# A change to a kernel

A Trainium2 kernel in Tile. Each change is traced through the code before it is run; then its result is given, and at the end why.

## The inputs

From the reference program:

~~~python
kernel_name = 'mk_adaln_ffn_d2_seqx_r4_bd91c2'
~~~

The reference program's inputs, by name, type and shape:

~~~text
x: float32 [128, 64, 1024]
cond_128: float32 [128, 128]
fside_S_0: float32 [64]
L0_cond_W0: float32 [128, 128]
L0_cond_b0: float32 [128]
L0_cond_W1: float32 [128, 128]
L0_cond_b1: float32 [128]
L0_cond_W2: float32 [128, 8]
L0_cond_b2: float32 [8]
L0_cond_weight: float32 [8, 64, 64, 1]
L0_cond_bias_k: float32 [8, 64]
L0_ffn_W_base: float32 [1024, 1024]
L0_ffn_b_base: float32 [1024]
L0_ffn_W_gate: float32 [8, 1024]
L0_ffn_W_thr: float32 [1, 1024]
L0_ffn_b_thr: float32 [1]
L0_ffn_A: float32 [8, 16, 1024]
L0_ffn_B: float32 [8, 1024, 16]
L1_cond_weight: float32 [64, 16, 9]
L1_cond_c_weight: float32 [64, 128]
L1_ffn_gate_w: float32 [8, 1024]
L1_ffn_base_w: float32 [1024, 1024]
L1_ffn_base_b: float32 [1024]
L1_ffn_lora_A: float32 [8, 16, 1024]
L1_ffn_lora_B: float32 [8, 1024, 16]
~~~

## The kernel

This version passes the check below. Parts that the changes do not touch are left out, as marked.

~~~python
# ... lines 1 to 3 stand in the diff
from concourse import mybir
from concourse.masks import make_identity
# ... lines 6 to 11 stand in the diff
AX = mybir.AxisListType
PSUM = bass.MemoryType.PSUM
DRAM = bass.MemoryType.DRAM
P = 128
H = 1024
KC = H // P
KH = KC // 2
NBLK = 64
NSUP = NBLK // 2
E = 8
ER = 128
NG = ER + 10
CUT = {
# ... lines 25 to 27 left out
NR = 292
NCOL = 2 * 290 + 2 * 292
PIECE = 73
@with_exitstack
def two_layers(
    ctx: ExitStack,
    tc: tile.TileContext,
# ... lines 35 to 41 stand in the diff
    lb0: bass.AP,
    toep: bass.AP,
    w1a: bass.AP,
    w1b: bass.AP,
    bias1: bass.AP,
    lb1: bass.AP,
    out: bass.AP,
):
    nc = tc.nc
# ... lines 51 to 56 stand in the diff
    res = ctx.enter_context(tc.tile_pool(name="res", bufs=2))
    ps_m = ctx.enter_context(tc.tile_pool(name="ps_m", bufs=2, space=PSUM))
    ps_c = ctx.enter_context(tc.tile_pool(name="ps_c", bufs=6, space=PSUM))
    def psm(name):
# ... lines 61 to 85 stand in the diff
            (0, P), (P, 2 * P), (2 * P, 3 * P), (3 * P, 3 * P + E), (3 * P + E, 3 * P + E + 64),
            (3 * P + E + 64, 3 * P + E + 65), (3 * P + E + 65, 3 * P + E + 66),
# ... lines 88 to 94 stand in the diff
    nc.gpsimd.iota(iota, pattern=[[1, E]], base=0, channel_multiplier=0, allow_small_or_imprecise_dtypes=True)
    diag = const.tile([P, 8, P], F32, name="diag", tag="toep")
    nc.gpsimd.memset(diag[:, 0:4], 0.0)
    nbthr = const.tile([P, 1], F32, name="nbthr")
    nc.vector.tensor_scalar_mul(nbthr, bthr_sb, -1.0)
    def xtile(name, slot):
        return xin.tile([P, 8 * (P + 1)], F32, name=name, tag=f"x{slot}")
    def load_x(i):
        t = xtile(f"x_{i}", i // 2 % 2)
        nc.sync.dma_start(out=t[:, 0:H], in_=x[i])
        return t[:, 0:H]
    def split(t, raw, c):
        nc.scalar.copy(t[:, 0, c], raw)
        nc.vector.tensor_sub(t[:, 1, c], raw, t[:, 0, c].bitcast(F32))
    class Weights:
        SUMS = {5: (0, 1), 6: (3, 5), 7: (3, 0), 4: (2, 6)}
# ... lines 111 to 160 stand in the diff
            self.w = {
                (g, p): dram.tile([P, 2, KH * CUT[g][0]], F32, name=f"wd{g}{p}") for g in "ab" for p in (4, 5, 6, 7)
            }
            self.queue = []
            self.pair = 3
            self.steps = self.all()
        def slot(self, i, k=1):
            v = self.room[:, i * PIECE : (i + k) * PIECE]
            return v if k == 1 else v.rearrange("p (k c) -> p k c", k=k)
        def later(self, out, in_):
            self.queue.append((out, in_))
        def split(self, s, dst, c0, m):
            i = self.pair
            self.pair = 8 - i
            hi, lo = self.slot(i)[:, 0:m], self.slot(i + 1)[:, 0:m]
            nc.vector.tensor_copy(hi.bitcast(FR), s)
            nc.vector.tensor_sub(lo.bitcast(FR), s, hi)
            self.later(dst[:, :, c0 : c0 + m], self.slot(i, 2)[:, :, 0:m])
        def all(self):
            units = [(W, c) for W in (W1a, W1b) for c in range(0, KH * W.n, PIECE)]
            def load(i, u, q):
                if u < len(units):
                    W, c = units[u]
                    m = min(PIECE, KH * W.n - c)
                    self.later(self.slot(i)[:, 0:m], W.src[:, q, c : c + m])
            for i in range(3):
                load(i, 0, i)
            yield
            yield
            for u, (W, c) in enumerate(units):
                m = min(PIECE, KH * W.n - c)
                s0, s1, s2 = (self.slot(i)[:, 0:m] for i in range(3))
                nc.gpsimd.tensor_sub(s0, s1, s0)
                yield
                self.split(s0, self.w[W.g, 5], c, m)
                nc.gpsimd.tensor_sub(s1, s2, s1)
                nc.gpsimd.tensor_sub(s0, s2, s0)
                load(2, u, 3)
                yield
                self.split(s1, self.w[W.g, 7], c, m)
                load(1, u + 1, 1)
                yield
                self.split(s0, self.w[W.g, 6], c, m)
                nc.gpsimd.tensor_sub(s2, s2, s0)
                load(0, u + 1, 0)
                yield
                self.split(s2, self.w[W.g, 4], c, m)
                load(2, u + 1, 2)
                yield
        def step(self):
            for out_, in_ in self.queue:
# ... lines 212 to 219 stand in the diff
        nc.scalar.dma_start(out=t, in_=src.partition_broadcast(P))
        return t
    order = tc.manual_schedule()
    order.__enter__()
    def spin(name, n):
        t = psc(name)
        for _ in range(n):
            nc.tensor.matmul(t, lhsT=warm[:, 0:P], rhs=warm, start=True, stop=True)
    W0a = Weights(w0a, 0, "a")
# ... lines 229 to 312 stand in the diff
        def __init__(self, name):
            self.name = name
            self.op = {}
# ... lines 316 to 324 stand in the diff
            nc.scalar.copy(h, self.t[p])
            l = half.tile([P, KH, P], FR, name=f"l{p}_{self.name}", tag="l" + p)
            nc.vector.tensor_sub(l, self.t[p], h.bitcast(F32))
            self.op[p] = (h, l)
        def s1(self, eng=nc.gpsimd):
            self.new("S1")
            eng.tensor_add(self.t["S1"], self.t["A21"], self.t["A22"])
        def s2(self):
            self.t["S2"] = t = self.t["A11"]
            nc.vector.tensor_sub(t, self.t["S1"], t)
        def s3(self):
            self.t["S3"] = t = self.t["A21"]
            nc.vector.tensor_sub(t, self.t["A11"], t)
# ... lines 338 to 366 stand in the diff
        wt = w[p]
        for k in range(KH):
            for m, (lhs, rhs) in enumerate(((h, 0), (h, 1), (l, 0))):
                nc.tensor.matmul(
                    ps[:, 0:n], lhsT=lhs[:, k], rhs=wt[:, rhs, k],
                    start=first and k == 0 and m == 0, stop=k == KH - 1 and m == 2,
                    skip_group_check=not first,
                )
    class Nothing:
        def __getattr__(self, name):
            return lambda *_: None
    class Pair:
        def __init__(self, src, layer, Wa, Wb, B, gating):
            self.name = src.name
            self.src = src
            self.W, self.B = {"a": Wa, "b": Wb}, B
            self.gating = gating
            self.bank = {}
            self.r = {}
            self.hw = {}
# ... lines 387 to 392 left out
        def rtile(self, g, what, bufs=1):
# ... lines 394 to 398 left out
        def part(self, g, what):
            n = CUT[g][0]
            nc.vector.tensor_add(self.rtile(g, what), self.bank[g + "Y"][:, 0:n], self.r[g + "p1"][:, 0:n])
# ... lines 402 to 433 left out
        def moe(self, g, b):
            t, d = {"X": (0, 0), "Z": (0, 1), "V": (1, 0), "Y": (1, 1)}[b]
            n, _, off = CUT[g]
# ... lines 437 to 444 left out
        def add_resid(self, eng, dst, g, t, d, other=None):
# ... lines 446 to 453 left out
        def done(self, g, b):
# ... lines 455 to 457 left out
            if b == "X":
                self.rtile(g, "c11", 2)
                dst = self.r[g + "c11"]
                self.add_resid(nc.vector, dst, g, 0, 0, self.bank[g + "X"])
            else:
                dst = src = self.r[g + {"Z": "r1", "V": "r2", "Y": "p1"}[b]]
                if g + b == "bZ":
                    self.rtile(g, "c11", 2)
                    dst = self.r[g + "c11"]
                nc.vector.tensor_add(dst[:, o:m], self.bank[g + b][:, o:m], src[:, o:m])
            self.src.store(t, c0, c1, dst[:, o:m])
    def pieces(v, row, c0, c1):
        _, nrow, width = v.shape
# ... lines 471 to 485 left out
    def gate0(nm, g):
# ... lines 487 to 497 left out
        ad = small.tile([P, E], F32, name=f"ad_{nm}", tag="ad")
        nc.vector.tensor_scalar(ad, ex, er, th, ALU.mult, ALU.subtract)
        nc.vector.tensor_scalar_max(ad, ad, 0.0)
        ws = small.tile([P, 1], F32, name=f"ws_{nm}", tag="ws")
        nc.vector.tensor_reduce(ws, ad, AX.X, ALU.add)
        wz = small.tile([P, 1], F32, name=f"wz_{nm}", tag="wz")
        nc.vector.scalar_tensor_tensor(wz, ws, 0.0, ws, ALU.is_equal, ALU.add)
        nc.vector.reciprocal(wz, wz)
        w = small.tile([P, E], F32, name=f"w_{nm}", tag="wt")
        nc.vector.tensor_scalar(w, ad, wz, 2.0, ALU.mult, ALU.mult)
        return w
    class Source0(Tokens):
        def __init__(self, j):
            super().__init__(f"a{j}")
            self.rows = aggb
            self.j = j
            self.x = {}
            self.ab = {}
        def loads(self, after=None):
            for t in (1, 0):
                i = 2 * self.j + t
                self.x[t] = load_x(i)
            self.mixing()
# ... lines 521 to 529 stand in the diff
        def block(self, t, n):
            p = (("A11", "A12"), ("A21", "A22"))[t][n]
            self.new(p)
            m = psm(f"mx_{self.name}_{t}_{n}")
            xt = self.x[t]
            dg = diag[:, 2 * (self.j % 2) + t, :]
            for q in range(KH):
                k = KH * n + q
                nc.tensor.matmul(
                    m[:, q * P : (q + 1) * P], lhsT=xt[:, k * P : (k + 1) * P], rhs=dg, start=True, stop=True
                )
            nc.vector.tensor_add(
                self.t[p],
                m.rearrange("p (k c) -> p k c", k=KH),
                self.ab[t].unsqueeze(1).to_broadcast([P, KH, P]),
            )
        def plus(self, t):
            nc.gpsimd.tensor_add(self.x[t], self.x[t], bias0_sb)
# ... lines 548 to 556 left out
    def gate1(nm, g):
# ... lines 558 to 574 left out
        nc.vector.scalar_tensor_tensor(
            o2, iota, ix[:, 1:2], w2.to_broadcast([P, E]), ALU.is_equal, ALU.mult
        )
        w = small.tile([P, E], F32, name=f"w_{nm}", tag="wt")
        nc.vector.tensor_add(w, o1, o2)
        return w
    class Source1(Tokens):
        def __init__(self, j):
            super().__init__(f"b{j}")
            self.rows = ctxb
            self.j = j
            self.x = {}
            self.ab = {}
            self.r = {}
        def loads(self):
            for t in (1, 0):
                i = 2 * self.j + t
                xf = xtile(f"xc_{i}", 0)
                xc = xf.rearrange("p (s t) -> p s t", s=8)
                nc.gpsimd.memset(xc[0:64, :, 0:1], 0.0)
                nc.gpsimd.memset(xc[64:128, :, P : P + 1], 0.0)
                v = x1[i].rearrange("(g c) s t -> s c g t", c=16)
                for s in range(8):
# ... lines 598 to 603 stand in the diff
            for t in (0, 1):
                i = 2 * self.j + t
                r = xtile(f"xr_{i}", 1)
                rv = r[:, 0:H].rearrange("p (s t) -> p s t", s=8)
                nc.sync.dma_start(out=rv[:, 4:8], in_=x1[i][:, 0:4])
                nc.sync.dma_start(out=rv[:, 0:4], in_=x1[i][:, 4:8])
                self.r[t] = r[:, 0:H]
        def residual_plus(self):
            for t in (0, 1):
                nc.gpsimd.tensor_add(self.r[t], self.r[t], bias1_sb)
        def block(self, t, n):
            lo_, hi_ = (("A11", "A12"), ("A21", "A22"))[t]
            if n == 0:
                self.new(lo_)
                self.new(hi_)
            m = psm(f"cv_{self.name}_{t}_{n}")
            xc = self.x[t]
            for g in range(4):
                for j in range(2):
                    nc.tensor.matmul(
                        m[:, g * P : (g + 1) * P],
                        lhsT=xc[:, 4 * n + g, j : j + P],
                        rhs=toep_sb[:, g, j, :],
                        start=j == 0,
                        stop=j == 1,
                    )
            mv = m.rearrange("p (g q o) -> p g q o", g=4, q=8)
            bv = self.ab[t][:, 64 * n : 64 * n + 64].rearrange("p (g o) -> p g o", g=4).unsqueeze(2)
            for q0, p in ((0, lo_), (KH, hi_)):
                nc.vector.tensor_add(
                    self.t[p][:, :, 64 * n : 64 * n + 64].rearrange("p q (g o) -> p g q o", g=4),
                    mv[:, :, q0 : q0 + KH],
                    bv.to_broadcast([P, 4, KH, 16]),
                )
        def resid(self, t, c0, c1):
# ... lines 639 to 656 stand in the diff
        pr.prod("a", 6)
        pr.part("a", "r1")
        at("a6")
        pr.prod("a", 2)
        pr.gate(0)
        pr.src.residual_plus()
        at("a2")
        pr.prod("a", 7)
        pr.part("a", "r2")
        pr.rest("a")
        at("a7")
        pr.prod("a", 5)
        pr.both("a")
        at("a5")
        pr.prod("a", 4)
        pr.turn(0)
        pr.gate(1)
# ... lines 674 to 681 stand in the diff
        pr.prod("b", 4)
        nxt.block(1, 0)
        nxt.block(1, 1)
        nxt.load_ab(0)
        pr.turn(1)
        at("b4")
        pr.prod("b", 1)
        pr.keep("b")
        nxt.s1()
        nxt.parts("A22")
        for b in "VY":
            pr.moe("a", b)
            pr.done("a", b)
        at("b1")
        pr.prod("b", 6)
        pr.part("b", "r1")
        pr.rest("b")
        nxt.block(0, 0)
        nxt.block(0, 1)
        nxt.plus(1)
        at("b6")
        pr.prod("b", 2)
        nxt.parts("A11")
        nxt.s3()
        nxt.s2()
        at("b2")
        pr.prod("b", 7)
        pr.part("b", "r2")
        nxt.parts("S2")
        at("b7")
        pr.prod("b", 5)
        pr.both("b")
        nxt.plus(0)
        nxt.parts("A12")
        for b in "XV":
            pr.moe("b", b)
            pr.done("b", b)
        nxt.s4()
        at("b5")
        pr.prod("b", 3)
        nxt.parts("S3")
        for b in "YZ":
            pr.moe("b", b)
            pr.done("b", b)
        nxt.parts("S1")
        nxt.parts("S4")
# ... lines 728 to 872 stand in the diff
        src = nxt
    order.__exit__(None, None, None)
def _layout(a):
    import numpy as np
    f = {k: np.asarray(v) for k, v in a.items()}
    perm = np.arange(H).reshape(P, 8)[:, [4, 5, 6, 7, 0, 1, 2, 3]].T.reshape(-1)
    major = np.arange(H).reshape(P, 8).T.reshape(-1)
    def weights(base, low, gates, order, rows):
        bt = base.T[:, order]
        head = np.zeros((H, NG), np.float32)
        head[:, 0:ER] = low.reshape(ER, H).T
        n = ER
        for g in gates:
            head[:, n : n + g.shape[0]] = g.T
            n += g.shape[0]
        res = []
        for g in "ab":
            n, halves, _ = CUT[g]
            q = np.zeros((2, 2, P, KH, n), np.float32)
            for d, (o, c0, c1) in enumerate(halves):
                w = np.zeros((H, n), np.float32)
                if o:
# ... lines 895 to 904 stand in the diff
        for n, halves, off in CUT.values():
            for d, (o, c0, c1) in enumerate(halves):
                res[:, off + d * n + o : off + d * n + o + c1 - c0] = bt[:, c0:c1]
        return res
    w0 = weights(
        f["L0_ffn_W_base"], f["L0_ffn_A"], [f["L0_ffn_W_gate"], f["L0_ffn_W_thr"]], perm,
        lambda w: w.reshape(2, KH, P, -1).transpose(0, 2, 1, 3),
    )
    ident = np.arange(H)
    w1 = weights(
        f["L1_ffn_base_w"], f["L1_ffn_lora_A"], [f["L1_ffn_gate_w"]], ident,
        lambda w: w.reshape(P, 2, KH, -1).transpose(1, 0, 2, 3),
    )
    mw = f["L0_cond_weight"][..., 0]
    cw = f["L1_cond_weight"].reshape(4, 16, 16, 9)
    toep = np.zeros((8, 16, 4, 2, 8, 16), np.float32)
    for s in range(8):
        for j in range(2):
            for p in range(8):
                k = 8 * j + s - p
                if 0 <= k <= 8:
                    toep[s, :, :, j, p, :] = cw[:, :, :, k].transpose(2, 0, 1)
    d = {
        "x": f["x"].reshape(NBLK, P, H),
        "chain": np.concatenate(
            [
                f["cond_128"].T, f["L0_cond_W0"], f["L0_cond_W1"], f["L0_cond_W2"], f["L1_cond_c_weight"].T,
                f["L0_cond_b0"].reshape(P, 1), f["L0_cond_b1"].reshape(P, 1),
            ],
# ... lines 934 to 947 stand in the diff
    return {k: np.ascontiguousarray(v) for k, v in d.items()}
def kernel(**inputs):
    import concourse.bacc as bacc
    from concourse.bass_utils import run_bass_kernel_spmd as run
    nc = bacc.Bacc("TRN2", target_bir_lowering=False, num_devices=1)
    arrays, args = {}, []
    for name, a in _layout(inputs).items():
        arrays[f"in_{name}"] = a
        args.append(nc.dram_tensor(f"in_{name}", a.shape, mybir.dt.from_np(a.dtype), kind="ExternalInput").ap())
    args.append(nc.dram_tensor("out_0", (NBLK, P, H), F32, kind="ExternalOutput").ap())
    with tile.TileContext(nc) as tc:
        two_layers(tc, *args)
    r = run(nc, [arrays], core_ids=[0])
    return r.results[0]["out_0"].reshape(P, 64, H)
~~~

## The check

Each version is built for the chip and then run in the instruction-level simulator with its race detector on. The run must end, and the outputs must be finite and agree with the reference within bounds. A version can fail by a data race, a semaphore race, a deadlock, NaN or inf, wrong values, a read of memory that it has not written, or a refusal by the build. The simulator fills memory that was never written with NaN and refuses most reads of bytes that still belong to an earlier tile. Tile gives a tile its slot at its first write; tiles of one tag take their slots in the order in which the code first writes them, while other ready work may be reordered; a deadlock over slots is found when the kernel is built.

## Change 1, to the kernel above

~~~diff
--- before.py
+++ after.py
@@ -1,3 +1,4 @@
+import itertools
 from contextlib import ExitStack
 import concourse.bass as bass
 import concourse.tile as tile
@@ -6,6 +7,7 @@
 from concourse._compat import with_exitstack
 F32 = mybir.dt.float32
 FR = mybir.dt.float32r
+BF = mybir.dt.bfloat16
 U32 = mybir.dt.uint32
 AF = mybir.ActivationFunctionType
 ALU = mybir.AluOpType
@@ -35,7 +37,9 @@
     x: bass.AP,
     chain: bass.AP,
     rows: bass.AP,
-    mixwb: bass.AP,
+    mixi: bass.AP,
+    mixw: bass.AP,
+    mixb: bass.AP,
     w0a: bass.AP,
     w0b: bass.AP,
     bias0: bass.AP,
@@ -51,6 +55,7 @@
     const = ctx.enter_context(tc.tile_pool(name="const", bufs=1))
     dram = ctx.enter_context(tc.tile_pool(name="dram", bufs=1, space=DRAM))
     wa_pool = ctx.enter_context(tc.tile_pool(name="wa", bufs=1))
+    wb_pool = ctx.enter_context(tc.tile_pool(name="wb", bufs=1))
     xin = ctx.enter_context(tc.tile_pool(name="xin", bufs=2))
     half = ctx.enter_context(tc.tile_pool(name="half", bufs=1))
     small = ctx.enter_context(tc.tile_pool(name="small", bufs=2))
@@ -61,25 +66,35 @@
         return ps_m.tile([P, 512], F32, name=name, tag="m")
     def psc(name):
         return ps_c.tile([P, 512], F32, name=name, tag="c")
-    start = tc.tile_pool(name="start", bufs=1)
-    startup = start.__enter__()
-    warm = startup.tile([P, 512], mybir.dt.bfloat16, name="warm")
+    def room(pool, tag):
+        return pool.tile([P, 2, KH * CUT[tag[1]][0]], F32, name=f"room_{tag}_{next(serial)}", tag=tag)
+    serial = itertools.count()
+    warm = res.tile([P, 512], BF, name="warm", tag="c11", bufs=2)
     nc.vector.memset(warm, 0.0)
-    hot = startup.tile([P, 1], F32, name="hot")
+    scratch = const.tile([P, 2 * NCOL], F32, name="scratch", tag="lora")
+    taken = 0
+    def take(n):
+        nonlocal taken
+        taken += n
+        return scratch[:, taken - n : taken]
+    hot = take(1)
     nc.scalar.activation(hot, warm[:, 0:1], AF.Gelu)
-    chain_sb = startup.tile([P, 3 * P + E + 64 + 2], F32, name="chain_sb")
+    chain_sb = take(3 * P + E + 64 + 2)
     nc.sync.dma_start(out=chain_sb, in_=chain)
-    mixwb_sb = startup.tile([P, 64 * 65], F32, name="mixwb_sb")
-    nc.gpsimd.memset(mixwb_sb[:, 0 : 32 * 65], 0.0)
-    nc.vector.memset(mixwb_sb[:, 32 * 65 :], 0.0)
-    for q in range(4):
-        nc.sync.dma_start(out=mixwb_sb[0:E, q * 1040 : (q + 1) * 1040], in_=mixwb[:, q * 1040 : (q + 1) * 1040])
-    attT = startup.tile([P, P], F32, name="attT")
-    nc.vector.memset(attT, 0.0)
-    rows_sb = startup.tile([P, E + 64], F32, name="rows_sb")
+    rows_sb = take(E + 64)
     nc.scalar.dma_start(out=rows_sb, in_=rows[0 : E + 64].partition_broadcast(P))
     bthr_sb = const.tile([P, 1], F32, name="bthr_sb")
     nc.scalar.dma_start(out=bthr_sb, in_=rows[E + 64 :].partition_broadcast(P))
+    mixi_sb = take(E * 64)
+    nc.sync.dma_start(out=mixi_sb, in_=mixi)
+    mix_room = room(wb_pool, "wb2").rearrange("p a c -> p (a c)")[:, 0:2048].rearrange("p (a c) -> p a c", a=4)
+    mixw_sb, agg = mix_room[:, 0:2], mix_room[:, 2:4]
+    nc.gpsimd.memset(mixw_sb, 0.0)
+    mixb_sb = take(64)
+    nc.vector.memset(mixb_sb, 0.0)
+    nc.sync.dma_start(out=mixb_sb[0:E], in_=mixb)
+    attT = take(P)
+    nc.vector.memset(attT, 0.0)
     cond_sb, cW0_sb, cW1_sb, cW2_sb, cwT_sb, cb0_sb, cb1_sb = (
         chain_sb[:, c0:c1]
         for c0, c1 in (
@@ -88,7 +103,6 @@
         )
     )
     cb2_sb, fs_sb = rows_sb[:, 0:E], rows_sb[:, E : E + 64]
-    mixw_sb, mixb_sb = mixwb_sb[:, 0 : 64 * 64], mixwb_sb[:, 64 * 64 :]
     ident = const.tile([P, P], F32, name="ident")
     make_identity(nc, ident)
     iota = const.tile([P, E], F32, name="iota")
@@ -111,50 +125,45 @@
         def __init__(self, src, layer, g):
             self.src, self.layer, self.g = src, layer, g
             self.n = CUT[g][0]
+            self.pool = wa_pool if g == "a" else wb_pool
             self.w = {}
             self.raw = {}
         def __getitem__(self, p):
             return self.w[p]
-        def alloc(self, pool, ps=range(1, 8)):
-            for p in ps:
-                self.w[p] = pool.tile(
-                    [P, 2, KH, self.n], FR, name=f"w{self.layer}{self.g}{p}", tag=f"w{self.g}{p}"
-                )
-        def load(self, ks, room, q0=0):
-            nq = room.shape[2]
-            for i, k in enumerate(ks):
-                nc.sync.dma_start(out=room[:, i], in_=self.src[k][:, q0 : q0 + nq])
-            for q in range(nq):
-                self.raw[(1, 0, 3, 2)[q0 + q], ks] = room[:, :, q]
-        def sum(self, p, ks, room=None, eng=nc.gpsimd):
+        def alloc(self, p):
+            self.w[p] = self.pool.tile(
+                [P, 2, KH, self.n], FR, name=f"w{self.layer}{self.g}{p}", tag=f"w{self.g}{p}"
+            )
+        def view(self, r):
+            return r[:, 0 : KH * self.n].rearrange("p (k c) -> p k c", k=KH)
+        def load(self, p, r, eng=nc.sync):
+            eng.dma_start(out=r[:, 0 : KH * self.n], in_=self.src[:, (1, 0, 3, 2).index(p)])
+            self.raw[p] = self.view(r)
+        def sum(self, p, r=None):
             a, b = self.SUMS[p]
-            if room is None:
-                room = self.raw[a if p == 4 else b, ks]
-            eng.tensor_sub(room, self.raw[a, ks], self.raw[b, ks])
-            self.raw[p, ks] = room
-        def move(self, p, ks, room):
-            nc.scalar.copy(room, self.raw[p, ks])
-            self.raw[p, ks] = room
-        def split(self, p, ks):
-            split(self.w[p], self.raw[p, ks], slice(ks[0], ks[-1] + 1))
+            r = self.raw[a if p in (4, 6) else b] if r is None else self.view(r)
+            nc.gpsimd.tensor_sub(r, self.raw[a], self.raw[b])
+            self.raw[p] = r
+        def split(self, p):
+            self.alloc(p)
+            for k in range(0, KH, 2):
+                split(self.w[p], self.raw[p][:, k : k + 2], slice(k, k + 2))
     class Lora:
         def __init__(self, src, name):
             self.src, self.name = src, name
-        def load(self):
+        def load(self, r, eng=nc.sync):
+            self.raw = r[:, 0:NCOL]
+            eng.dma_start(out=self.raw, in_=self.src)
+        def split(self):
+            self.alloc()
+            split(self.t, self.raw, slice(0, NCOL))
+        def alloc(self):
             self.t = const.tile([P, 2, NCOL], FR, name=self.name, tag="lora")
-            for g in "ab":
-                n, _, off = CUT[g]
-                for d in range(2):
-                    c = slice(off + d * n, off + d * n + n)
-                    r = res.tile([P, NR], F32, name=f"{self.name}{off}_{d}", tag="c11", bufs=2)
-                    nc.sync.dma_start(out=r[:, 0:n], in_=self.src[:, c])
-                    split(self.t, r[:, 0:n], c)
-        def load_at(self, room):
-            self.raw = room
-            nc.sync.dma_start(out=room, in_=self.src)
-        def split(self):
-            self.t = const.tile([P, 2, NCOL], FR, name=self.name, tag="lora")
-            split(self.t, self.raw, slice(0, NCOL))
+        def part(self, i):
+            c = slice(i * NCOL // 4, (i + 1) * NCOL // 4)
+            r = res.tile([P, NR], F32, name=f"{self.name}{i}", tag="c11", bufs=2)[:, 0 : NCOL // 4]
+            nc.sync.dma_start(out=r, in_=self.src[:, c])
+            split(self.t, r, c)
     class Ahead:
         def __init__(self):
             self.room = diag[:, 4:8].rearrange("p k c -> p (k c)")
@@ -212,8 +221,8 @@
                 nc.scalar.dma_start(out=out_, in_=in_)
             self.queue = []
             next(self.steps, None)
-        def fetch(self, W, pool, p):
-            W.alloc(pool, (p,))
+        def fetch(self, W, p):
+            W.alloc(p)
             nc.gpsimd.dma_start(out=W[p], in_=self.w[W.g, p].rearrange("p h (k c) -> p h k c", k=KH))
     def bias_row(src, name):
         t = const.tile([P, H], F32, name=name, tag="bias")
@@ -229,84 +238,110 @@
     W0b = Weights(w0b, 0, "b")
     W1a = Weights(w1a, 1, "a")
     W1b = Weights(w1b, 1, "b")
-    W0a.alloc(wa_pool)
-    K01, K23 = (0, 1), (2, 3)
-    for ks in (K01, K23):
-        W0a.load(ks, startup.tile([P, 2, 4, W0a.n], F32, name=f"st0a{ks[0]}"))
-    xs = {t: load_x(t) for t in (1, 0)}
-    queue = [(p, ks) for p in (1, 2, 3, 6, 7, 5, 4) for ks in (K01, K23)]
-    def fill(n):
-        for _ in range(min(n, len(queue))):
-            W0a.split(*queue.pop(0))
+    B0 = Lora(lb0, "lora0")
+    B1 = Lora(lb1, "lora1")
+    r4, r6, r1, r5, r7 = (room(wb_pool, f"wb{p}") for p in (4, 6, 1, 5, 7))
+    xs = {}
+    W0a.load(1, r4[:, 0])
+    xs[1] = load_x(1)
+    W0a.load(0, r4[:, 1])
+    W0a.load(3, r6[:, 0])
+    xs[0] = load_x(0)
+    W0a.load(2, r6[:, 1])
+    for q in range(2):
+        nc.sync.dma_start(out=mixw_sb[0:E, q], in_=mixw[:, q * 512 : (q + 1) * 512])
+    W0b.load(1, r5[:, 0])
+    W0b.load(0, r5[:, 1])
+    W0b.load(3, r7[:, 0])
+    W0b.load(2, r7[:, 1])
+    bias0_sb = bias_row(bias0, "bias0_sb")
     spin("spin0", 8)
     hid = psm("hid0")
     nc.tensor.matmul(hid[:, 0:P], lhsT=cW0_sb, rhs=cond_sb, start=True, stop=True)
-    h1 = startup.tile([P, P], F32, name="h1")
+    h1 = take(P)
     nc.scalar.activation(h1, hid[:, 0:P], AF.Gelu, bias=cb0_sb)
     spin("spin1", 1)
     hid = psm("hid1")
     nc.tensor.matmul(hid[:, 0:P], lhsT=cW1_sb, rhs=h1, start=True, stop=True)
-    h2 = startup.tile([P, P], F32, name="h2")
+    h2 = take(P)
     nc.scalar.activation(h2, hid[:, 0:P], AF.Gelu, bias=cb1_sb)
     nc.scalar.activation(hot, h2[:, 0:1], AF.Exp)
     spin("spin2", 1)
     lg_ps = psm("lg_ps")
     nc.tensor.matmul(lg_ps[:, 0:E], lhsT=h2, rhs=cW2_sb, start=True, stop=True)
     spin("spin3", 6)
-    lg = startup.tile([P, E], F32, name="lg")
+    sel = take(2 * P).rearrange("p (t b c) -> p t b c", t=2, b=2)
+    nc.vector.tensor_copy(
+        sel, ident[:, 0:4].rearrange("p (t b) -> p t b", t=2).unsqueeze(3).to_broadcast([P, 2, 2, 64])
+    )
+    lg = take(E)
     nc.vector.tensor_add(lg, lg_ps[:, 0:E], cb2_sb)
-    nmx = startup.tile([P, 1], F32, name="nmx0")
+    nmx = take(1)
     nc.vector.tensor_reduce(nmx, lg, AX.X, ALU.max, negate=True)
-    fill(1)
-    att = startup.tile([P, E], F32, name="att")
-    asum = startup.tile([P, 1], F32, name="asum")
+    att, asum = take(E), take(1)
     nc.scalar.activation(att, lg, AF.Exp, bias=nmx, accum_out=asum)
-    arec = startup.tile([P, 1], F32, name="arec")
+    arec = take(1)
     nc.vector.reciprocal(arec, asum)
     nc.vector.tensor_scalar_mul(att, att, arec)
-    fill(1)
+    bc_ps = psm("bc_ps")
+    for t in range(2):
+        nc.tensor.matmul(
+            bc_ps[:, t * E : (t + 1) * E], lhsT=sel[:, t].rearrange("p b c -> p (b c)"), rhs=att,
+            start=True, stop=True,
+        )
     at_ps = psm("at_ps")
     nc.tensor.transpose(at_ps[0:E, 0:P], att, ident)
+    bc = take(2 * E)
+    nc.vector.tensor_copy(bc, bc_ps[:, 0 : 2 * E])
     nc.vector.tensor_copy(attT[0:E], at_ps[0:E, 0:P])
-    spin("spin4", 2)
+    W0a.split(1)
+    def first_mix(t):
+        acc = take(64)
+        m = mixi_sb.rearrange("p (e o) -> p e o", e=E)
+        for e in range(E):
+            s = bc[:, t * E + e : t * E + e + 1]
+            if e == 0:
+                nc.vector.tensor_scalar_mul(acc, m[:, e], s)
+                continue
+            for r0, r1_, dst in (
+                ((0, P, acc),)
+                if e < E - 1
+                else ((0, 64, diag[0:64, t, 0:64]), (64, P, diag[64:P, t, 64:P]))
+            ):
+                nc.vector.scalar_tensor_tensor(
+                    dst, m[r0:r1_, e], s[r0:r1_], acc[r0:r1_], ALU.mult, ALU.add
+                )
+    ab0 = take(2 * P)
     ab_ps = psm("ab_ps")
-    nc.tensor.matmul(ab_ps[:, 0:64], lhsT=attT, rhs=mixb_sb, start=True, stop=True)
-    ab = startup.tile([P, 64], F32, name="ab")
-    nc.vector.tensor_copy(ab, ab_ps[:, 0:64])
+    for b in range(4):
+        nc.tensor.matmul(
+            ab_ps[:, b * 64 : b * 64 + 64], lhsT=attT[:, b : b + 1].to_broadcast([P, P]), rhs=mixb_sb,
+            start=True, stop=True,
+        )
+    nc.tensor.matmul(ab_ps[:, 256:320], lhsT=attT, rhs=mixb_sb, start=True, stop=True)
+    nc.tensor.matmul(ab_ps[:, 320:384], lhsT=cond_sb, rhs=cwT_sb, start=True, stop=True)
+    first_mix(1)
+    nc.vector.tensor_copy(ab0, ab_ps[:, 0:256])
+    first_mix(0)
+    ab, cx = take(64), take(64)
+    nc.vector.tensor_copy(ab, ab_ps[:, 256:320])
+    nc.vector.tensor_add(cx, ab_ps[:, 320:384], fs_sb)
     aggb = dram.tile([NBLK, P], F32, name="aggb")
     nc.scalar.dma_start(out=aggb.rearrange("n (b o) -> (n b) o", b=2), in_=ab)
-    for ks in (K01, K23):
-        W0a.sum(5, ks)
-        W0a.sum(6, ks, startup.tile([P, 2, W0a.n], F32, name=f"ts0a{ks[0]}"))
-    agg = startup.tile([P, 64, 64], F32, name="agg")
-    av = agg.rearrange("b i o -> b (i o)")
-    for q in range(8):
-        mp = psc(f"mp_{q}")
-        nc.tensor.matmul(mp, lhsT=attT, rhs=mixw_sb[:, q * 512 : (q + 1) * 512], start=True, stop=True)
-        if q % 2:
-            nc.vector.tensor_copy(av[:, q * 512 : (q + 1) * 512], mp)
-        else:
-            nc.scalar.copy(av[:, q * 512 : (q + 1) * 512], mp)
-        if q % 2:
-            fill(1)
-    cx_ps = psm("cx_ps")
-    nc.tensor.matmul(cx_ps[:, 0:64], lhsT=cond_sb, rhs=cwT_sb, start=True, stop=True)
-    spin("spin5", 8)
-    cx = startup.tile([P, 64], F32, name="cx")
-    nc.vector.tensor_add(cx, cx_ps[:, 0:64], fs_sb)
     ctxb = dram.tile([NBLK, P], F32, name="ctxb")
-    for t in (1, 0):
-        for b in range(2):
-            nc.sync.dma_start(
-                out=diag[64 * b : 64 * b + 64, t, 64 * b : 64 * b + 64], in_=agg[2 * t + b : 2 * t + b + 1]
-            )
+    nc.scalar.dma_start(out=ctxb.rearrange("n (b o) -> (n b) o", b=2), in_=cx)
+    for p in (5, 6, 7):
+        W0a.sum(p, r1[:, 0] if p == 6 else None)
     aggd = dram.tile([P, 64, 64], F32, name="aggd")
-    nc.sync.dma_start(out=aggd, in_=agg)
-    nc.scalar.dma_start(out=ctxb.rearrange("n (b o) -> (n b) o", b=2), in_=cx)
-    for p in (7, 4):
-        for ks in (K01, K23):
-            W0a.sum(p, ks)
-    fill(4)
+    def mixing(q):
+        mp = psm(f"mp_{q}")
+        nc.tensor.matmul(mp, lhsT=attT, rhs=mixw_sb[:, q % 2], start=True, stop=True)
+        nc.scalar.copy(agg[:, q % 2], mp)
+        nc.sync.dma_start(
+            out=aggd.rearrange("b i o -> b (i o)")[:, q * 512 : (q + 1) * 512], in_=agg[:, q % 2]
+        )
+        if q < 6:
+            nc.sync.dma_start(out=mixw_sb[0:E, q % 2], in_=mixw[:, (q + 2) * 512 : (q + 3) * 512])
     x1 = [dram.tile([P, KC, P], F32, name=f"x1_{i}", tag=f"x1_{i}") for i in range(NBLK)]
     SLOT = {"A21": "ta", "A22": "tb", "A12": "tb", "S1": "tc", "A11": "td"}
     class Tokens:
@@ -316,9 +351,9 @@
             self.t = {}
         def new(self, p):
             self.t[p] = half.tile([P, KH, P], F32, name=f"{p}_{self.name}", tag=SLOT[p])
-        def load_ab(self, t, pool=None):
+        def load_ab(self, t):
             i = 2 * self.j + t
-            self.ab[t] = (pool or res).tile([P, P], F32, name=f"ab{t}_{self.name}", tag=f"ab{t if pool else 0}", bufs=1)
+            self.ab[t] = res.tile([P, P], F32, name=f"ab{t}_{self.name}", tag="ab", bufs=1)
             nc.sync.dma_start(out=self.ab[t], in_=self.rows[i].partition_broadcast(P))
         def parts(self, p):
             h = half.tile([P, KH, P], FR, name=f"h{p}_{self.name}", tag="h" + p)
@@ -338,29 +373,6 @@
         def s4(self):
             self.t["S4"] = t = self.t["A12"]
             nc.vector.tensor_sub(t, t, self.t["S2"])
-        def all(self, fill):
-            self.block(0, 0)
-            self.parts("A11")
-            self.block(1, 0)
-            self.block(1, 1)
-            self.s1(nc.vector)
-            self.parts("A22")
-            self.s3()
-            self.s2()
-            self.parts("S2")
-            self.block(0, 1)
-            fill(1)
-            self.parts("A12")
-            fill(1)
-            self.s4()
-            self.parts("S3")
-            fill(1)
-            self.parts("S1")
-            fill(1)
-            self.parts("S4")
-            fill(10)
-            self.plus(1)
-            self.plus(0)
     LEFT = {1: "A11", 2: "A12", 3: "S4", 4: "A22", 5: "S1", 6: "S2", 7: "S3"}
     def prod(p, ps, tok, w, n, first):
         h, l = tok.op[LEFT[p]]
@@ -521,9 +533,6 @@
         def mixing(self):
             for t in (1, 0):
                 i = 2 * self.j + t
-                if self.j == 0:
-                    self.load_ab(t, startup)
-                    continue
                 dg = diag[:, 2 * (self.j % 2) + t, :]
                 for b in range(2):
                     nc.sync.dma_start(out=dg[64 * b : 64 * b + 64, 64 * b : 64 * b + 64], in_=aggd[2 * i + b])
@@ -598,6 +607,8 @@
                     o = 1 if s < 4 else 0
                     nc.sync.dma_start(out=xc[16 * s : 16 * s + 16, :, o : o + P], in_=v[s])
                 self.x[t] = xc
+                if t and not self.j:
+                    nc.sync.dma_start(out=toep_sb, in_=toep)
         def plus(self, t):
             pass
         def residual(self):
@@ -639,18 +650,17 @@
             return pieces(self.r[t].rearrange("p (s t) -> p t s", s=8), lambda u: u, c0, c1)
         def store(self, t, c0, c1, src):
             nc.sync.dma_start(out=out[2 * self.j + t][:, c0:c1], in_=src)
-    def run_pair(pr, nxt, steps=None, late=False):
+    def run_pair(pr, nxt, steps=None):
         steps = steps or {}
         def at(place):
             for f in steps.get(place, ()):
                 f()
         def loads():
+            nxt.load_ab(1)
             nxt.loads()
-            nxt.load_ab(1)
         pr.src.residual()
         at("a0")
-        if not late:
-            loads()
+        loads()
         pr.prod("a", 1)
         pr.keep("a")
         at("a1")
@@ -674,8 +684,6 @@
         at("a4")
         pr.prod("a", 3)
         at("a3")
-        if late:
-            loads()
         for b in "XZ":
             pr.moe("a", b)
             pr.done("a", b)
@@ -728,145 +736,98 @@
         at("b3")
     src = Source0(0)
     src.x = xs
-    src.mixing()
-    bias0_sb = bias_row(bias0, "bias0_sb")
-    src.all(fill)
-    B0 = Lora(lb0, "lora0")
-    B0.load()
-    start.__exit__(None, None, None)
-    wb_pool = ctx.enter_context(tc.tile_pool(name="wb", bufs=1))
-    K0, K1, K2, K3 = ((k,) for k in range(KH))
-    class Second:
-        def __init__(self, W, slot):
-            self.W, self.slot = W, slot
-        def spare(self, t):
-            r = half.tile([P, KH * P], F32, name=f"st{self.W.layer}{t}{len(self.W.raw)}", tag=t)
-            return r[:, 0 : self.W.n].unsqueeze(1)
-        def load0(self):
-            W = self.W
-            for ks in (K0, K1):
-                t = xtile(f"st{W.layer}{ks[0]}", self.slot)
-                W.load(ks, t[:, 0 : 3 * W.n].rearrange("p (k q c) -> p k q c", k=1, q=3))
-        def load1(self):
-            W = self.W
-            self.own = wb_pool.tile([P, 2, 4, W.n], F32, name=f"st{W.layer}w", tag="wb5")
-            W.load(K23, self.own[:, :, 0:2])
-            W.load(K23, self.own[:, :, 2:3], 3)
-            for ks, t, q in ((K0, "tc", 3), (K1, "td", 3), (K2, "ta", 2), (K3, "tb", 2)):
-                W.load(ks, self.spare(t).unsqueeze(1), q)
-        def sums0(self):
-            W = self.W
-            for i, ks in enumerate((K0, K1)):
-                W.sum(5, ks, self.own[:, i, 3:4])
-                t = res.tile([P, NR], F32, name=f"ws{W.layer}{i}", tag="c11", bufs=2)
-                W.sum(6, ks, t[:, 0 : W.n].unsqueeze(1))
-                W.sum(7, ks)
-        def raws0(self):
-            W = self.W
-            for p in (2, 1, 3):
-                for ks in (K0, K1):
-                    W.split(p, ks)
-            for ks in (K0, K1):
-                W.sum(4, ks, eng=nc.vector)
-        def rest0(self):
-            W = self.W
-            for p in (6, 7, 4):
-                for ks in (K0, K1):
-                    W.split(p, ks)
-            for ks, t in ((K0, "tc"), (K1, "td")):
-                W.move(5, ks, self.spare(t))
-        def raws1(self):
-            W = self.W
-            W.split(1, K23)
-            W.sum(5, K23)
-            W.split(2, K23)
-            for i, ks in enumerate((K2, K3)):
-                W.split(3, ks)
-                for p in (0, 1, 2, 5):
-                    W.raw[p, ks] = W.raw[p, K23][:, i : i + 1]
-                t = res.tile([P, NR], F32, name=f"ws{W.layer}{i + 2}", tag="c11", bufs=2)
-                W.sum(6, ks, t[:, 0 : W.n].unsqueeze(1))
-                W.sum(4, ks)
-                W.sum(7, ks)
-        def rest1(self):
-            W = self.W
-            for ks, t in ((K2, "ta"), (K3, "tb")):
-                W.move(5, ks, self.spare(t))
-            for p in (6, 4, 7):
-                for ks in (K2, K3):
-                    W.split(p, ks)
-            W.alloc(wb_pool, (5,))
-            for ks in (K0, K1, K2, K3):
-                W.split(5, ks)
-    two0 = Second(W0b, 1)
-    two0.load0()
+    src.ab = {t: ab0[:, t * P : (t + 1) * P] for t in range(2)}
+    src.block(1, 0)
+    src.block(1, 1)
+    src.s1(nc.vector)
+    src.block(0, 0)
+    src.parts("A11")
+    mixing(0)
+    mixing(1)
+    src.s3()
+    src.s2()
+    src.parts("S2")
+    W0a.split(6)
+    src.block(0, 1)
+    src.parts("A12")
+    W0a.split(2)
+    W0a.sum(4)
+    def step(*fs):
+        return [lambda: [f() for f in fs]]
+    def spare():
+        W = W0b
+        rooms = [half.tile([P, KH * P], F32, name=f"room_{t}", tag=t) for t in ("ta", "tb", "tc", "td")]
+        for k, r in enumerate(rooms):
+            nc.scalar.copy(r[:, 0 : W.n], W.raw[5][:, k])
+        W.raw[5] = rooms
+    def split5():
+        W = W0b
+        W.alloc(5)
+        for k in range(KH):
+            split(W[5], W.raw[5][k][:, 0 : W.n], k)
+    def part(W, p):
+        return lambda: W.split(p)
+    def total(W, p):
+        return lambda: W.sum(p)
+    def left(p):
+        return lambda: src0.parts(p)
+    src0 = src
     steps0 = {
-        "a0": [lambda: W0b.alloc(wb_pool, (1, 2, 3, 4, 6, 7)), two0.load1, two0.sums0],
-        "a1": [two0.raws0],
-        "a6": [two0.rest0],
-        "a2": [two0.raws1],
-        "a7": [two0.rest1],
+        "a1": step(lambda: mixing(2), lambda: mixing(3), left("S3"), part(W0a, 7), part(W0b, 1), total(W0b, 5)),
+        "a6": step(lambda: mixing(4), lambda: mixing(5), left("S1"), part(W0a, 5), part(W0b, 3), total(W0b, 7), total(W0b, 6)),
+        "a2": step(
+            lambda: mixing(6), lambda: mixing(7), left("A22"), part(W0a, 4), part(W0b, 2), total(W0b, 4),
+            lambda: src0.plus(1), lambda: src0.plus(0),
+        ),
+        "a7": step(src0.s4, left("S4"), part(W0a, 3), B0.alloc, lambda: B0.part(0), lambda: B0.part(1)),
+        "a4": step(part(W0b, 4), lambda: B0.part(2), lambda: B0.part(3)),
+        "a3": step(spare, part(W0b, 6), part(W0b, 7), split5),
     }
-    B1 = Lora(lb1, "lora1")
     ahead = Ahead()
-    class Change:
-        def __init__(self):
-            self.raw = {}
-        def load(self, pool, tag, *ws):
-            room = pool.tile([P, 2, KH * CUT[tag[1]][0]], F32, name=f"st_{tag}", tag=tag)
-            for i, (W, p) in enumerate(ws):
-                r = room[:, i, 0 : KH * W.n].rearrange("p (k c) -> p k c", k=KH)
-                nc.sync.dma_start(
-                    out=r, in_=W.src[:, {1: 0, 3: 2, 2: 3}[p]].rearrange("p (k c) -> p k c", k=KH)
-                )
-                self.raw[W.g, p] = r
-        def split(self, W, p):
-            W.alloc(wa_pool if W is W1a else wb_pool, (p,))
-            for k in (0, 2):
-                nc.scalar.copy(W[p][:, 0, k : k + 2], self.raw[W.g, p][:, k : k + 2])
-                nc.vector.tensor_sub(
-                    W[p][:, 1, k : k + 2], self.raw[W.g, p][:, k : k + 2], W[p][:, 0, k : k + 2].bitcast(F32)
-                )
-        def fetch(self, W, p):
-            ahead.fetch(W, wa_pool if W is W1a else wb_pool, p)
-    change = Change()
-    def do(name, *args):
-        return lambda: getattr(change, name)(*args)
-    def load_lora():
-        room = wb_pool.tile([P, 2, KH * NR], F32, name="st_lora1", tag="wb7")
-        B1.load_at(room[:, 0, 0:NCOL])
-    steps_mid = {k: [ahead.step] for k in ("a6", "a2", "a5", "b1", "b6", "b7")}
+    rooms = {}
+    def load(W, p, tag, i=0):
+        def go():
+            if i == 0:
+                rooms[tag] = room(W0a.pool if tag[1] == "a" else W0b.pool, tag)
+            r = rooms[tag][:, i]
+            (B1.load(r, nc.scalar) if W is B1 else W.load(p, r, nc.scalar))
+        return go
+    def fetch(W, p):
+        return lambda: ahead.fetch(W, p)
+    def load_bias():
+        nonlocal bias1_sb
+        bias1_sb = bias_row(bias1, "bias1_sb")
+    bias1_sb = None
+    steps_mid = {k: [ahead.step] for k in ('a6', 'a2', 'a5', 'b4', 'b1', 'b6')}
     steps_last = {
-        "a1": [do("load", wa_pool, "wa1", (W1a, 2), (W1a, 3))],
-        "a2": [do("fetch", W1a, 6)],
-        "a7": [do("split", W1a, 2)],
-        "a5": [do("fetch", W1a, 7)],
-        "a3": [do("fetch", W1a, 5), do("split", W1a, 3)],
-        "b4": [do("load", wb_pool, "wb4", (W1a, 1), (W1b, 1)), do("fetch", W1a, 4)],
-        "b1": [do("split", W1a, 1)],
-        "b6": [do("load", wb_pool, "wb6", (W1b, 2), (W1b, 3))],
-        "b2": [do("split", W1b, 1)],
-        "b7": [do("fetch", W1b, 4)],
-        "b5": [load_lora],
-        "b3": [do("split", W1b, 2)],
+        "a1": step(load(W1a, 2, "wa1")),
+        "a6": step(load(W1a, 3, "wa1", 1)),
+        "a5": step(part(W1a, 2)),
+        "a4": step(fetch(W1a, 6)),
+        "a3": step(fetch(W1a, 7), part(W1a, 3), load_bias),
+        "b4": step(load(W1a, 1, "wb4")),
+        "b6": step(load(W1b, 1, "wb4", 1), part(W1a, 1), fetch(W1a, 5)),
+        "b2": step(fetch(W1a, 4), load(W1b, 2, "wb6")),
+        "b7": step(part(W1b, 1), load(W1b, 3, "wb6", 1)),
+        "b5": step(load(B1, 0, "wb7")),
+        "b3": step(part(W1b, 2)),
     }
     steps1 = {
-        "a1": [do("split", W1b, 3)],
-        "a6": [B1.split, do("fetch", W1b, 6)],
-        "a2": [do("fetch", W1b, 5)],
-        "a5": [do("fetch", W1b, 7)],
+        "a1": step(fetch(W1b, 4), part(W1b, 3)),
+        "a6": step(B1.split),
+        "a7": step(fetch(W1b, 6)),
+        "a4": step(fetch(W1b, 5)),
+        "a3": step(fetch(W1b, 7)),
     }
     for j in range(NSUP):
         last_ = j == NSUP - 1
         if last_:
             toep_sb = const.tile([P, 4, 2, P], F32, name="toep_sb", tag="toep")
-            nc.sync.dma_start(out=toep_sb, in_=toep)
         nxt = Source1(0) if last_ else Source0(j + 1)
         run_pair(
-            Pair(src, 0, W0a, W0b, B0, gate0), nxt, steps_last if last_ else steps_mid if j else steps0, j == 0
+            Pair(src, 0, W0a, W0b, B0, gate0), nxt, steps_last if last_ else steps_mid if j else steps0
         )
         src = nxt
-    bias1_sb = bias_row(bias1, "bias1_sb")
     for j in range(NSUP):
         nxt = Source1(j + 1) if j + 1 < NSUP else Nothing()
         run_pair(Pair(src, 1, W1a, W1b, B1, gate1), nxt, None if j else steps1)
@@ -895,10 +856,8 @@
                     w[:, 0:o] = head
                 w[:, o : o + c1 - c0] = bt[:, c0:c1]
                 q[:, d] = rows(w)
-            res.append(q.reshape(4, P, KH, n)[[0, 1, 3, 2]].transpose(2, 1, 0, 3))
+            res.append(q.reshape(4, P, KH * n)[[0, 1, 3, 2]].transpose(1, 0, 2))
         return res
-    def wide(q):
-        return q.transpose(1, 2, 0, 3).reshape(P, 4, -1)
     def lora(b, order):
         bt = b.transpose(0, 2, 1).reshape(ER, H)[:, order]
         res = np.zeros((ER, NCOL), np.float32)
@@ -934,14 +893,16 @@
             axis=1,
         ),
         "rows": np.concatenate([f["L0_cond_b2"], f["fside_S_0"], f["L0_ffn_b_thr"]]),
-        "mixwb": np.concatenate([mw.transpose(0, 2, 1).reshape(E, 64 * 64), f["L0_cond_bias_k"]], axis=1),
+        "mixi": np.concatenate([mw.transpose(2, 0, 1).reshape(64, E * 64)] * 2),
+        "mixw": mw.transpose(0, 2, 1).reshape(E, 64 * 64),
+        "mixb": f["L0_cond_bias_k"],
         "w0a": w0[0],
         "w0b": w0[1],
         "bias0": f["L0_ffn_b_base"],
         "lb0": lora(f["L0_ffn_B"], perm),
         "toep": toep.reshape(P, 4, 2, P),
-        "w1a": wide(w1[0]),
-        "w1b": wide(w1[1]),
+        "w1a": w1[0],
+        "w1b": w1[1],
         "bias1": f["L1_ffn_base_b"][major],
         "lb1": lora(f["L1_ffn_lora_B"], ident),
     }
~~~

### Trace

1. Hunks in order.
 - Imports, `BF`: names only.
 - Arguments: `mixi`, `mixw`, `mixb` replace `mixwb`.
 - `wb_pool` opens early; the `start` pool goes.
 - Startup: `warm` moves to tag `c11`. Small buffers move into `scratch`, tag `lora`. `mixw_sb` and `agg` move into a room of tag `wb2`.
 - `Weights`/`Lora`: raw weights lie in whole-slot rooms; `sum` and `split` work per product.
 - `fetch`: no pool argument.
 - Start sequence: rooms r4, r6, r1, r5, r7; `sel`, `bc`, `first_mix`, `ab0`; `mixing(q)` fills `aggd` in eight parts.
 - `load_ab`: single tag `ab`. `all` is removed.
 - `Source0.mixing`: special case for j == 0 gone.
 - `Source1.loads`: now issues the `toep` load.
 - `run_pair`: `late` removed.
 - Main: new startup order and step tables.
 - Layout: weights become [P, 4, KH*n]; new `mixi`, `mixw`, `mixb`.

2. Does `scratch` hold every take? In order: 1 + 458 + 72 + 512 + 64 + 128 = 1235; h1 and h2 give 1491; `sel` 1747; `lg`, `nmx`, `att`, `asum`, `arec` 1766; `bc` 1782; `ab0` 2038; two `acc` 2166; `ab` and `cx` 2294. The tile has 2 * 1164 = 2328 columns, so it fits. The next tile of tag `lora` is `B0.alloc` at a7. The last scratch reader is `attT` in `mixing(7)` at a2, which comes earlier.

3. Do W0a weights fit rooms sized by `CUT["b"]`? `CUT` is left out. The passing code put `(W1a, 1)` into a `wb4` room with slice `0 : KH * W.n`, so n of a is at most n of b. With `NCOL = 2 * 290 + 2 * 292` this gives 290 and 292. A wb room then has 2 * 1168 = 2336 columns, enough for the 2048 of `mix_room`, and one half (1168) holds `NCOL` = 1164.

4. Is the weight order kept? `(1, 0, 3, 2).index(p)` sends p = 1, 0, 3, 2 to rows 0, 1, 2, 3. The old load assigned `(1, 0, 3, 2)[q0 + q]`, the same map. The new host reshape gives the same [P, 4, KH*n] array as the former `wide`, so `Ahead` still reads `W.src[:, q, c : c + m]` correctly.

5. Do the in-place sums destroy live data? W0a: `split(1)` precedes `sum(5)`, which overwrites raw 1. Sum 6 goes to `r1[:, 0]`. Sum 7 overwrites raw 0, whose only other reader, sum 5, is done. `split(2)` precedes `sum(4)`. W0b: split 1, sum 5 (a1); split 3, sums 7 and 6 (a6); split 2, sum 4 (a2). Every overwritten raw has already been split, or, for raw 0, has no reader left.

6. Are the wb slots free when W0b allocates?
 - wb1 at a1: r1's raw 6 was read by `split(6)` and `sum(4)` at startup.
 - wb2 at a2: allocated after `mixing(7)`.
 - wb4 at a4: W0a 7 was split at a1 and 5 at a6.
 - wb6 at a3: W0a 4 was split at a2 and 3 at a7.
 - wb7: r7 held W0b 4 (split at a4) and 6 (split just before).
 - wb5: raw 5 was moved to `rooms` by `spare`, and raw 7 was split just before.

 No cycle here.

7. Are the first mixing matrices right? `sel[k,t,b,c]` = ident[k, 2t+b], so `bc_ps` row (b,c) holds att[2t+b]. `mixi` row i + 64b holds mw[e, :, i]. The last trip, e = 7, writes the two diagonal quarters of `diag[:, t]`, and the off-diagonal ones stay zero from the memset. Each `ab0` half is the bias of batch entries 2t and 2t+1, equal to `aggb[t]`. The values agree.

8. Now the startup token tiles. `SLOT = {"A21": "ta", "A22": "tb", "A12": "tb", "S1": "tc", "A11": "td"}`, and `half` has `bufs=1`; `new` passes no override. The new order by hand:
 - `src.block(1, 0)`: A21 takes ta.
 - `src.block(1, 1)`: A22 takes tb.
 - `src.s1(nc.vector)`: S1 takes tc and reads A22.
 - `src.block(0, 0)`: A11 takes td, then `parts("A11")`.
 - `s3` is in place in ta, `s2` in place in td.
 - `src.block(0, 1)`: `self.new("A12")` asks for tb again, first written by a Vector `tensor_add`.

 Who still reads A22? The removed `all` called `parts("A22")` before its `block(0, 1)`, and `run_pair` does so at b1, before b6. The new startup does not. The read is `left("A22")` in the a2 entry of `steps0`, after `prod("a", 2)`.

9. Can the scheduler move that read ahead? `tc.manual_schedule()` is entered before this code, so the written order stands. On VectorE the A12 `tensor_add` comes before the `tensor_sub` of `parts("A22")`. On ScalarE the copy of `parts("A12")` comes before the copy of `parts("A22")`. The A12 write needs slot tb. Tile releases a slot only after all accessors of its tile. The last accessor of A22 stands behind the A12 write in the same Vector stream. The A12 write waits for A22's release, and that release waits for an instruction behind the A12 write: a cycle.

10. Could A22 be another tile at a2? `src0 = src` is the same object, and `self.t["A22"]` is set only by `new("A22")` in `block(1, 1)`. `s4` renames A12 only. So the tile is the tb one and the cycle stands.

11. Remaining places: `run_pair` now calls `loads()` right after a0. For j = 0, `nxt.loads()` ends in `self.mixing()`, which copies `aggd[2 * i + b]`, i = 3 then 2, whole 64 x 64 matrices. By then only `mixing(0)` and `mixing(1)` were issued, which is columns 0 to 1023 of 4096. `mixing(2)` to `mixing(7)` come at a1, a6 and a2. Columns 1024 to 4095 are read unwritten, a second fault. Formerly `late` and a full `aggd` store prevented it. It would only be seen when the kernel runs.

12. The later tables, briefly. In `steps_last`, wa1 is reused after `prod("a", 1)`, and wb4 is loaded at b4 after `prod("b", 4)`. `load_bias` at a3 of the last pair comes ahead of `residual_plus` in layer 1. `toep_sb` is loaded in `nxt.loads()` for t = 1, after the last diag blocks in the previous pair. None of these comes before the startup faults.

13. Weighing: the slot cycle on tb is present in every schedule that keeps the written order, and it is found when the kernel is built. The unwritten `aggd` read needs a run, so it ranks second. The forecast is a deadlock over the tb slot between A12 and A22.

Verdict before the run: it deadlocks (chance of passing: 3 in 100).

### Result

The version deadlocked.

~~~text
DeadlockException: Deadlock detected!
Tile A12_a0_327 (needed by I-333, InstTensorTensor from kernel.py::550) is waiting for a slot of tag 'tb' of pool 'half' (bufs=1); all of that tag's slots are held by A22_a0_286.
Tile mp_3_382 (needed by I-383, InstMatmult from kernel.py::338) is waiting for a slot of tag 'm' of pool 'ps_m' (bufs=2); all of that tag's slots are held by mp_2_377, mx_a0_0_1_328.
If the tiles on a line above must be live at the same time, raise bufs= for their tag or give some of them another tag.
  line 919, in kernel: with tile.TileContext(nc) as tc:
~~~

## Trying a fix

Steps 8 and 9 found the deadlock: `A12_a0_327` waits for `tb` behind `A22_a0_286`; `mp_3_382` waits for `m` only in consequence. Step 11's fault also needs mending: A22 must be split before block(0, 1), and pair 1's matrices loaded after `mixing(7)`.

~~~diff
--- before.py
+++ after.py
@@ -530,5 +530,6 @@
                 i = 2 * self.j + t
                 self.x[t] = load_x(i)
-            self.mixing()
+            if self.j != 1:
+                self.mixing()
         def mixing(self):
             for t in (1, 0):
@@ -749,4 +750,5 @@
     src.parts("S2")
     W0a.split(6)
+    src.parts("A22")
     src.block(0, 1)
     src.parts("A12")
@@ -777,8 +779,10 @@
         "a6": step(lambda: mixing(4), lambda: mixing(5), left("S1"), part(W0a, 5), part(W0b, 3), total(W0b, 7), total(W0b, 6)),
         "a2": step(
-            lambda: mixing(6), lambda: mixing(7), left("A22"), part(W0a, 4), part(W0b, 2), total(W0b, 4),
+            lambda: mixing(6), lambda: mixing(7), part(W0a, 4), part(W0b, 2), total(W0b, 4),
             lambda: src0.plus(1), lambda: src0.plus(0),
         ),
-        "a7": step(src0.s4, left("S4"), part(W0a, 3), B0.alloc, lambda: B0.part(0), lambda: B0.part(1)),
+        "a7": step(
+            lambda: nxt.mixing(), src0.s4, left("S4"), part(W0a, 3), B0.alloc, lambda: B0.part(0), lambda: B0.part(1)
+        ),
         "a4": step(part(W0b, 4), lambda: B0.part(2), lambda: B0.part(3)),
         "a3": step(spare, part(W0b, 6), part(W0b, 7), split5),
~~~

A22's last reads now precede the A12 write, so tb is released in written order; the hA22 and lA22 tiles are fresh and merely live longer. The loads of `diag` slices 2 and 3 come at a7, after all eight `aggd` stores and before their uses, which start at b4. No tile or space is added. The remaining risk is a fault in the rearranged startup or the later step tables that the build stop hid; recounting their slots shows none. Chance of passing: 83 in 100.

The patched version passed the check.

The run confirms that with both orders mended the build ends and the outputs agree; the patched version was not run on a chip. The patch cures the fault. It gives up the deferral of A22's split into "a2" and moves pair 1's `diag` loads from "a0" to "a7". No run tested the `aggd` hunks alone. Issuing all of `mixing(2)` to `mixing(7)` before `run_pair` would also mend that order, but would lose their spread.

## Why change 1 failed

The deciding rule comes from how Tile makes releases: a tile keeps its slot until all its accessors are done, so under `tc.manual_schedule()` none of them may stand behind the first write of the tile that takes the slot next, whether in one engine's written order or through a wait. Here the Vector `tensor_sub` of `parts("A22")` stood behind the A12 write on VectorE. Before the change, the removed `all` kept that order.

A DRAM tile filled in parts must likewise be complete in the written order before code reads all of it. Before the change, one store in startup filled `aggd`.

On a chip. The build stops while the instructions are being ordered, so no program exists and nothing reaches a chip.

The trace in hindsight. Step 8 found the pair and step 9 the cycle, and the result settles both. Step 8 left out the second wait, on tag `m`.

Step 11 is false in "Formerly `late` and a full `aggd` store prevented it": the full store was issued in startup, before any `run_pair`, so it sufficed without `late`. The fault that the step found, the read of `aggd` columns 1024 to 4095 before `mixing(2)` to `mixing(7)`, follows from the code, but no run showed it. The patched version lacks it: `if self.j != 1` skips the early call, and `nxt.mixing()` stands at "a7", after `mixing(7)` at "a2".

Step 3's 290 and 292 rest on `CUT`, which is left out, and on inference from `NCOL`.

To carry over. When a change defers work on a tile into a later step table under a manual schedule, list the tiles that share its tag and find the one that takes its slot next (with `bufs=1`, the next tile of the tag). A last reader written before that tile's first write is safe; one written after it must not be behind that write on its own engine or through a wait. Check likewise that a DRAM tensor now filled in parts is complete before the code that reads all of it.
